# A change to a kernel

A Trainium2 kernel in raw Bass. Each change is traced through the code before it is run; then its result is given, and at the end why.

## The inputs

The reference program's inputs, by name, type and shape:

~~~text
x: float32 [4, 56, 56, 128]
L0_conv_ln1_w: float32 [128]
L0_conv_ln1_b: float32 [128]
L0_conv_w_qkv: float32 [128, 384]
L0_conv_b_qkv: float32 [384]
L0_conv_rpb: float32 [4, 49]
L0_conv_w_proj: float32 [128, 128]
L0_conv_b_proj: float32 [128]
L0_conv_ln2_w: float32 [128]
L0_conv_ln2_b: float32 [128]
L0_conv_w_fc1: float32 [128, 512]
L0_conv_b_fc1: float32 [512]
L0_conv_w_fc2: float32 [512, 128]
L0_conv_b_fc2: float32 [128]
L1_attn_Wq: float32 [128, 128]
L1_attn_bq: float32 [128]
L1_attn_Wk: float32 [128, 128]
L1_attn_bk: float32 [128]
L1_attn_Wv: float32 [128, 128]
L1_attn_bv: float32 [128]
L1_ffn_sigma: float32 [16]
L1_ffn_phi: float32 [4096, 16]
L1_ffn_M_u: float32 [4, 3, 128, 128]
L1_ffn_M_phi_plus: float32 [4, 16, 128, 128]
L1_ffn_M_phi_minus: float32 [4, 16, 128, 128]
L1_ffn_log_weights: float32 [4]
L1_ffn_gumbel: float32 [4]
~~~

## The kernel

This version passes the check below. Parts that the changes do not touch are left out, as marked.

~~~python
import concourse.bass as bass
from concourse import mybir
from concourse.alu_op_type import AluOpType as ALU
from contextlib import ExitStack
import numpy as np
F32 = mybir.dt.float32
BF16 = mybir.dt.bfloat16
I32 = mybir.dt.int32
ACT = mybir.ActivationFunctionType
NB, T, C, NH, HD = 4, 3136, 128, 4, 32
G = 98
NJ = 8
# ... lines 13 to 16 left out
FC, NCH, SLOTS = 28, 28, 784
TERMS = [(0, 0), (0, 1), (1, 0), (0, 2), (1, 1), (2, 0), (1, 2)]
KT = 16 * len(TERMS) + 6
NT = 49
LEAD = 9
# ... lines 22 to 29 left out
        self.buf, self.at = buf, 0
# ... lines 31 to 43 left out
def spread_steps(plan, at, *events):
    plan.setdefault(at, []).extend(events)
def order_ab():
    early, late = {}, {}
    for b in range(NB):
        for J in range(NJ):
# ... lines 50 to 58 left out
            if J == NJ - 1:
# ... lines 60 to 62 left out
                for i in range(NJ):
# ... lines 64 to 66 left out
                    if b == 0 and i % 4 == 3:
                        spread_steps(early, a1 + 4, ("x_again", i // 4))
    p = LEAD + NT * 3 + 1
    spread_steps(late, p, ("p_load", 0))
    spread_steps(late, p + 2, ("p_pick", 0))
    for c in range(5):
        spread_steps(late, p + 4 + 5 * c, ("p_mix", c))
        spread_steps(late, p + 7 + 5 * c, ("p_split", c))
    spread_steps(late, p + 30, ("p_root", 0))
# ... lines 76 to 81 stand in the diff
        n = u - LEAD
        if u == 3:
# ... lines 84 to 87 left out
        for lag, k in ((5, "out"), (4, "keep"), (3, "v_load")):
# ... lines 89 to 110 left out
def last_block(i):
    return min(NJ - 1, (8 * i + 10) // 7)
# ... lines 113 to 119 stand in the diff
        self.psum = D["psum"]
        self.XR = sb("XR", [G, 3 * NJ, 512])
# ... lines 122 to 137 left out
        self.rs = z.part([NB * NJ, 4], G)
        self.nw = [z.part([4, 4], G) for _ in range(8)]
# ... lines 140 to 155 left out
        self.mp, self.mm, self.dif = (A[:, 1024 + 512 * i:1536 + 512 * i] for i in range(3))
        self.mo = [A[:, 2560 + 256 * i:2816 + 256 * i].bitcast(BF16) for i in range(2)]
        self.vp = [A[:, 784 * i:784 * i + 784].bitcast(BF16) for i in range(3)]
        self.vd = K0[0:G, 0:1792].rearrange("p (a x) -> p a x", a=8)
        self.ph = K0[0:G, 1792:2816].rearrange("p (a m k) -> p a m k", a=8, m=4)
# ... lines 161 to 166 stand in the diff
        return self.row(g).rearrange("j (m c) -> j m c", m=4)
    def bank(self, e, k, n, f=0):
# ... lines 169 to 176 left out
    def tensor(self, e):
        S = self.S
        po, pC = self.psum[6], self.psum[7]
        for k, n in self.order:
# ... lines 181 to 198 left out
            elif k == "scores":
                b, i, jx = n // NT, n // 7 % 7, n % 7
                if jx == 0:
                    e.wait_ge(S["spread"], n // 7 + 1)
                    e.wait_ge(S["k"], NJ * b + last_block(i) + 1)
                if n >= 2:
                    e.wait_ge(S["lmax"], n - 1)
# ... lines 206 to 219 left out
            elif k == "out":
# ... lines 221 to 225 left out
                vc, pt = self.VC[n % 4], self.PT[n % 3]
# ... lines 227 to 232 left out
            elif k == "m_proj":
                b, J = n // NJ, n % NJ
# ... lines 235 to 242 left out
            elif k == "m_turn":
                e.wait_ge(S["xnm"], n + 1)
                self.turn_rows(e, self.bank(e, k, n), self.XNm).then_inc(S["tm"], 1)
# ... lines 246 to 259 left out
            elif k == "m_cov":
                b, J = n // NJ, n % NJ
# ... lines 262 to 282 left out
            elif k == "a_apply":
                p = self.bank(e, k, n)
                e.wait_ge(S["xta"], n + 1)
                e.wait_ge(S["kvw"], 2 * (n // NJ) + 2)
                for m in range(4):
# ... lines 288 to 293 stand in the diff
                e.wait_ge(S["d_vd"], 16 * (n + 1))
                for a in range(8):
                    ins = e.matmul(p[:, 0:224], self.ph[:, a, :, :], self.vd[:, a, :], start=a == 0, stop=a == 7)
                ins.then_inc(S["vmul"], 1)
    def scalar(self, e):
        S, col = self.S, self.col
        for k, n in self.order:
# ... lines 301 to 318 left out
            elif k == "q_query":
                b, J = n // NJ, n % NJ
# ... lines 321 to 328 left out
            elif k == "q_key":
                b, J = n // NJ, n % NJ
                if J == 0 and b < 2:
                    e.wait_ge(S["kzero"], b + 1)
                if J == 0 and b >= 2:
                    e.wait_ge(S["scores"], NT * (b - 1))
# ... lines 335 to 375 left out
            elif k == "a_kv":
                e.wait_ge(S["cov"], NJ * n + NJ)
                if n:
                    e.wait_ge(S["addkv"], NJ * n)
                e.activation(self.kv[:, 0, :], self.psum[7][:, 0:128], ACT.Copy)
                e.activation(self.kv[:, 4, 0:1], self.psum[7][:, 128:129], ACT.Copy).then_inc(S["kvc"], 1)
            elif k == "a_turn":
# ... lines 383 to 386 left out
                e.activation(self.XTa[n % 2], p[:, 0:392], ACT.Copy).then_inc(S["xta"], 1)
            elif k == "p_pick":
                e.wait_ge(S["pz"], 1)
                e.activation(self.tm[:, 4:8], self.tm[:, 0:4], ACT.Exp, accum_out=self.tm[:, 17:18]).then_inc(S["pexp"], 1)
            elif k == "p_split":
                for par in range(2 if n < 4 else 1):
                    src, wide = (self.mp, self.dif)[par] if n < 4 else self.mm, 512 if n < 4 else 384
                    for i in range(3):
# ... lines 395 to 397 left out
                        else:
                            e.wait_ge(S["resid"], 2 * (2 * n + par) + i)
                        if t >= 2:
                            e.wait_ge(S[f"d_mo{t % 2}"], 16 * (t // 2))
                        e.activation(self.mo[t % 2][:, 0:wide], src[:, 0:wide], ACT.Copy).then_inc(S["cast"], 1)
            elif k == "p_root":
                for i in range(2):
                    if i == 0:
                        e.wait_ge(S["d_phi"], 16 * 12)
# ... lines 407 to 412 stand in the diff
                    e.wait_ge(S["root"], 2)
                else:
                    e.wait_ge(S["vcut"], n)
# ... lines 416 to 422 stand in the diff
            ins = v.bn_stats(self.st[:, m, :], self.row(g)[:, 128 * m:128 * m + 128])
        ch.tick(ins)
# ... lines 425 to 433 left out
        v.tensor_scalar(self.rs[:, g, :].bitcast(I32), w[:, 1, :].bitcast(I32), -1, 0x5f3759df,
                        ALU.mult, ALU.add).then_inc(self.S[f"var{k}"], 1)
    def normed(self, v, g, x):
        for m in range(4):
            ins = v.tensor_scalar(x[:, m, 0:128], self.row(g)[:, 128 * m:128 * m + 128],
# ... lines 439 to 445 stand in the diff
            elif k == "q_stats":
                if n < 24 and n % NJ == 0:
                    v.wait_ge(S[f"d_x{n // NJ}"], 16)
# ... lines 449 to 451 left out
            elif k == "q_value":
# ... lines 453 to 458 left out
                v.tensor_tensor(self.VS[n % 2].rearrange("j (m c) -> j m c", m=4), p[0:G, :].rearrange("j (m c) -> j m c", m=4),
                                self.rowb[0:G, 0:1, :].broadcast_to([G, 4, 128]), ALU.add).then_inc(S["v"], 1)
            elif k == "smax":
# ... lines 462 to 472 left out
                ins.then_inc(S["lmax"], 1)
# ... lines 474 to 519 left out
            elif k == "a_sum":
# ... lines 521 to 524 left out
                v.tensor_tensor(kv[:, 3, :], kv[:, 3, :], p[:, 0:128], ALU.add).then_inc(S["kvs"], 1)
# ... lines 526 to 532 left out
            elif k == "a_apply":
# ... lines 534 to 536 left out
                v.tensor_tensor(self.row(n), self.row(n), p[0:G, :], ALU.add).then_inc(S["t2"], 1)
                v.wait_ge(S["t2"], n + 1)
                self.moments(v, 3, n)
            elif k == "a_unorm":
# ... lines 541 to 543 left out
                self.normed(v, n, self.XNu[n % 2]).then_inc(S["xnu"], 1)
# ... lines 545 to 548 left out
            elif k == "p_split":
                for par in range(2 if n < 4 else 1):
                    src, wide = (self.mp, self.dif)[par] if n < 4 else self.mm, 512 if n < 4 else 384
                    for i in range(2):
                        t = 3 * (2 * n + par) + i
                        v.wait_ge(S["cast"], t + 1)
                        v.tensor_tensor(src[:, 0:wide], src[:, 0:wide], self.mo[t % 2][:, 0:wide], ALU.subtract).then_inc(S["resid"], 1)
            elif k == "p_root":
                sg = self.sg
                for i in range(2):
# ... lines 559 to 564 left out
                    ch.tick(v.tensor_tensor(sg[:, 3:4], sg[:, 3:4], s, ALU.mult))
                    v.wait_ge(ch.sem, ch.n)
# ... lines 567 to 572 stand in the diff
                    v.wait_ge(S["d_mo0"], 16 * 14)
                    v.wait_ge(S["d_mo1"], 16 * 13)
                v.wait_ge(S["vf"], n + 1)
                ch.tick(v.tensor_copy(self.vp[0][:, cs], self.vf))
                for i in (1, 2):
                    v.wait_ge(ch.sem, ch.n)
                    ch.tick(v.tensor_tensor(self.vf, self.vf, self.vp[i - 1][:, cs], ALU.subtract))
                    v.wait_ge(ch.sem, ch.n)
                    ins = v.tensor_copy(self.vp[i][:, cs], self.vf)
                    if i == 1:
# ... lines 583 to 589 stand in the diff
        v.wait_ge(ch.sem, ch.n)
        ch.tick(v.reduce_max(tm[:, 16:17], z, mybir.AxisListType.X))
        v.wait_ge(ch.sem, ch.n)
        v.tensor_scalar(z, z, tm[:, 16:17], None, ALU.subtract).then_inc(S["pz"], 1)
        v.wait_ge(S["pexp"], 1)
        ch.tick(v.reciprocal(tm[:, 18:19], tm[:, 17:18]))
# ... lines 596 to 616 left out
    def mix(self, v, c):
        S, w = self.S, self.D["wsel"]
        for half, dst in enumerate((self.mp, self.mm) if c < 4 else (self.mm,)):
# ... lines 620 to 622 left out
            for i in range(4):
# ... lines 624 to 630 left out
                else:
                    ins = v.scalar_tensor_tensor(dst[:, 0:wide], self.ML[ld % 2][:, 0:wide], w[:, i:i + 1], dst[:, 0:wide],
                                                 ALU.mult, ALU.add)
                ins.then_inc(S["mixed"], 1)
        if c < 4:
            if c:
                v.wait_ge(S["cast"], 6 * c)
            v.wait_ge(S["mixed"], 10 * c + 8)
            v.tensor_tensor(self.dif, self.mp, self.mm, ALU.subtract).then_inc(S["mixed"], 1)
# ... lines 640 to 646 stand in the diff
            q.wait_ge(ch.sem, ch.n)
            ch.tick(q.tensor_tensor(w[:, 2, :], w[:, 2, :], w[:, 0, :], ALU.mult))
            q.wait_ge(ch.sem, ch.n)
            ch.tick(q.tensor_scalar(w[:, 2, :], w[:, 2, :], -0.5, 1.5, ALU.mult, ALU.add))
# ... lines 651 to 655 left out
        if k == 0:
            m_ = self.mv[:, g, :, 0]
            ch.tick(q.tensor_tensor(m_, m_, y, ALU.mult))
            q.wait_ge(ch.sem, ch.n)
# ... lines 660 to 666 stand in the diff
                q.memset(self.XNc[:, :, 128:129], 1.0).then_inc(S["one0"], 1)
                q.memset(self.SB[0], 0.0).then_inc(S["zero"], 1)
# ... lines 669 to 685 left out
            elif k == "spread":
                b, i = n // 7, n % 7
                q.wait_ge(S["q"], NJ * b + (8 * i + 7) // 7 + 1 if i < 6 else NJ * b + NJ)
# ... lines 689 to 692 left out
                src = self.qT[b % 2].rearrange("c (r w) -> c r w", w=56)[:, 8 * i:8 * i + 8, :].rearrange(
# ... lines 694 to 703 left out
            elif k == "m_proj":
# ... lines 705 to 707 left out
                q.tensor_tensor(self.rows(n), self.rows(n), self.rowb[0:G, 1:2, :].broadcast_to([G, 4, 128]),
                                ALU.add).then_inc(S["addp"], 1)
                self.inverse_root(q, 1, n)
            elif k == "m_norm":
                q.wait_ge(S["xnm"], n + 1)
                q.tensor_tensor(self.rows(n), self.rows(n), self.rowb[0:G, 2:3, :].broadcast_to([G, 4, 128]),
                                ALU.add).then_inc(S["addf"], 1)
# ... lines 715 to 719 left out
            elif k == "a_norm":
                q.wait_ge(S["xna"], n + 1)
                q.wait_ge(S["kvw"], 2 * (n // NJ) + 2)
                q.tensor_tensor(self.rows(n), self.rows(n), self.kv[0:G, 4:5, :].broadcast_to([G, 4, 128]),
                                ALU.add).then_inc(S["addkv"], 1)
            elif k == "a_apply":
                self.inverse_root(q, 3, n)
            elif k == "p_load":
                q.wait_ge(S["scores"], 3 * NT)
                q.memset(self.sg, 1.0)
                q.memset(self.ph, 0.0).then_inc(S["pset"], 1)
# ... lines 731 to 736 stand in the diff
            "(J r) w c -> (J r w c)", r=7).rearrange("(J j x) -> j J x", J=NJ, j=G)[:, J0:J1, :])
    n_rest = 16 * (2 + 4 + 5 + 3 + 3)
    def setup(self, e, part):
        S, D, col = self.S, self.D, self.col
        zero = self.SB[0].rearrange("p a b -> p (a b)")
        biasD = D["biasD"]
        if part == 0:
            self.load_x(e, 0, 0, NJ).then_inc(S["d_x0"], 16)
# ... lines 745 to 751 left out
        elif part == 1:
            e.wait_ge(S["d_big"], 16)
            for h in range(NH):
                for qi in range(8):
                    dst = bass.AP(biasD.tensor, h * 12544 + qi * 1582, [[197, 8], [14, 7], [1, 7]])
                    src = bass.AP(D["rpb"].tensor, h * 49, [[0, 8], [7, 7], [1, 7]])
                    e.dma_start(dst, src).then_inc(S["d_rpb"], 16)
# ... lines 759 to 768 left out
        else:
            self.load_x(e, 1, 0, NJ).then_inc(S["d_x1"], 16)
# ... lines 771 to 781 left out
            self.load_x(e, 2, 0, NJ).then_inc(S["d_x2"], 16)
    def sync(self, e):
        S, D = self.S, self.D
        for k, n in self.order:
            if k == "setup":
                self.setup(e, n)
            elif k == "q_value":
                b, J = n // NJ, n % NJ
# ... lines 790 to 792 left out
            elif k == "v_load":
# ... lines 794 to 800 left out
                if n >= 4:
                    e.wait_ge(S["pv"], n - 3)
                for c in range(2):
                    e.dma_start(self.VC[n % 4][:, c, :], D["Vd"][b, 8 * i + 7 * c:8 * i + 7 * c + 7, 8 * jx:8 * jx + 14, :]
                                ).then_inc(S[f"d_vc{n % 4}"], 16)
# ... lines 806 to 812 stand in the diff
                e.dma_start(D["Un"][b, G * J:G * J + G, :].rearrange("j (m c) -> j m c", m=4),
                            self.XNu[n % 2][:, :, 0:128]).then_inc(S[f"d_un{n % 2}"], 16)
            elif k == "x_again":
                e.wait_ge(S["d_t2a" if n == 0 else "d_t2b"], 64)
                self.load_x(e, 3, 4 * n, 4 * n + 4).then_inc(S[f"d_x{3 + n}"], 16)
            elif k == "p_load":
                e.wait_ge(S["scores"], 3 * NT)
                e.dma_start(self.lg[:, 0:4], row_of(D["log_w"])).then_inc(S["d_pick"], 16)
                e.dma_start(self.lg[:, 4:8], row_of(D["gumbel"])).then_inc(S["d_pick"], 16)
                e.dma_start(self.mk, D["c_msk"].rearrange("(o i) j -> o i j", o=1).broadcast_to([128, 4, 8])).then_inc(S["d_pick"], 16)
                e.wait_ge(S["pset"], 1)
                for q in range(4):
                    e.dma_start(self.sg[32 * q:32 * q + 16, 0:1], col_of(D["sigma"])).then_inc(S["d_phi"], 16)
                phv = D["phi"][0:3136].rearrange("(a j m) k -> j a m k", j=G, m=4)
                for a in range(8):
                    e.dma_start(self.ph[:, a, :, 0:16], phv[:, a]).then_inc(S["d_phi"], 16)
            elif k == "p_mix":
                flat = lambda a: a.rearrange("k d e -> (k d e)").rearrange("(p x) -> p x", p=128)
                for half, M in enumerate((D["M_pp"], D["M_pm"]) if n < 4 else (D["M_u"],)):
                    for i in range(4):
# ... lines 833 to 838 left out
                        src = flat(M[i])[:, 512 * n:512 * n + 512] if n < 4 else flat(M[i])
                        e.dma_start(self.ML[ld % 2][:, 0:512 if n < 4 else 384], src).then_inc(S[f"d_ml{ld % 2}"], 16)
            elif k == "p_split":
                for par in range(2 if n < 4 else 1):
                    for i in range(3):
                        t = 3 * (2 * n + par) + i
                        e.wait_ge(S["cast"], t + 1)
                        if n < 4:
                            dst = D["Mbf"][par, i].rearrange("k x -> (k x)").rearrange("(p x) -> p x", p=128)[:, 512 * n:512 * n + 512]
# ... lines 848 to 853 stand in the diff
                e.dma_start(self.vd, D["c_vdft"][:, :, 224 * n:224 * n + 224]).then_inc(S["d_vd"], 16)
            elif k == "p_store":
                e.wait_ge(S["vcut"], 7)
                for i, (_, v) in enumerate(TERMS):
                    for q in range(4):
                        e.dma_start(D["VbD"][q % 2, 16 * i:16 * i + 16, :, 56 * (q // 2):56 * (q // 2) + 56],
                                    self.vp[v][32 * q:32 * q + 16, :].rearrange("k (c x) -> k c x", c=NCH)).then_inc(S["d_vb"], 16)
FRONT_SIGNALS = ("""
    big one0 zero kzero qbias bias spread scores lmax prob pn turn keep pv orow
    tq xnq xtq qmm q kmm k vmm v proj x1 addp xnm addf tm xtm fc1 hid fc2 x2 xnc cov
    kvc kv1 kvmm kvb kv2 kvsum kvs kvw xna ta xta app addkv t2 xnu
# ... lines 865 to 871 stand in the diff
        self.D, self.S, self.f = D, S, front
        XR, W = front.XR, front.W
        self.psum = D["psum"]
        self.F = XR[:, 8:24, :].rearrange("p a b -> p (a b)")[:, 0:6272].rearrange("p (c a x) -> p c a x", c=2, a=4)
        self.U = [v.rearrange("d (s m r) -> d s m r", m=4, r=2)
                  for v in (front.kP[1].rearrange("p a b -> p (a b)")[:, 0:3136], front.qT[1][:, :])]
        w = Carver(W)
        self.UA, self.UR, self.EV, self.OD = ([w.part([4, 256], G) for _ in range(2)] for _ in range(4))
        self.rev = D["rev"]
    def slot(self, i):
        return self.psum[(2, 3, 4, 6)[i % 4]]
    def wait_slot(self, e, i):
        if i >= 4:
            w, r = (i - 4) // 10, (i - 4) % 10
            if r < 2:
# ... lines 887 to 958 stand in the diff
        self.Gm = sb("Gm", [128, 2, 112, 128])
        self.V = [sb(f"V{i}", [KT, 2, 112], BF16) for i in range(2)]
        self.TW = [sb(f"TW{i}", [128, 3, FC]) for i in range(2)]
        self.UL = sb("UL", [128, NB, FC, 8])
# ... lines 963 to 967 left out
    def order():
        out = [("load", 0, 0)] + [("filter", 0, i) for i in range(32)]
        for s in range(2 * NCH):
            ch, par = s // 2, s % 2
# ... lines 972 to 989 left out
    def tensor(self, e):
        S = self.S
        e.wait_ge(S["zb"], 1)
        for k, s, i in self.order():
            ch, par = s // 2, s % 2
            if k == "filter":
                t = 32 * s + i
                if i == 0:
                    if s == 0:
                        e.wait_ge(S["d_m"], 16 * 18)
# ... lines 1000 to 1028 left out
    def evict_filter(self, e, s, i):
        src = self.psum[(32 * s + i) % 4].rearrange("d (e x) -> d x e", x=128)[:, 0:112, :]
# ... lines 1031 to 1036 left out
        ch = s // 2
# ... lines 1038 to 1043 left out
    def scalar(self, e):
        S = self.S
        for k, s, i in self.order():
            if k == "filter" and i % 2 == 0:
                dst, src = self.evict_filter(e, s, i)
                e.activation(dst, src, ACT.Copy).then_inc(S["gm_act"], 1)
            elif k == "sums" and s % 2 and i in (7, 13):
                dst, src = self.evict_sums(e, s, i // 4)
                e.activation(dst, src, ACT.Copy).then_inc(S["ys_act"], 1)
    def vector(self, v):
        S = self.S
        for k, s, i in self.order():
            if k == "filter" and i % 2:
                dst, src = self.evict_filter(v, s, i)
                v.tensor_copy(dst, src).then_inc(S["gm_dve"], 1)
            elif k == "sums" and s % 2 and i in (3, 11):
# ... lines 1060 to 1066 stand in the diff
                continue
            u, u7, w, tmp = self.UL, self.U7[c % 2], self.TW[c % 2], self.tmp
# ... lines 1069 to 1093 left out
    def sync(self, e):
        S, D = self.S, self.D
        for k, c, _ in self.order():
            if k == "load":
                if c >= 2:
                    e.wait_ge(S["gmm"], 64 * (c - 1))
                    e.wait_ge(S["u7"], c - 1)
                e.dma_start(self.V[c % 2][:, :, :], D["VbD"][:, :, c, :].rearrange("a k x -> k a x")).then_inc(S[f"d_v{c % 2}"], 16)
                e.dma_start(self.TW[c % 2][:, :, :], D["c_tw"][:, FC * c:FC * c + FC].rearrange("(o a) s -> o a s", o=1
                            ).broadcast_to([128, 3, FC])).then_inc(S[f"d_tw{c % 2}"], 16)
                if c:
                    e.wait_ge(S["u7"], c)
                e.dma_start(self.UL.rearrange("d b s x -> d b (s x)"), D["Ud"][:, :, FC * 8 * c:FC * 8 * c + FC * 8]
                            ).then_inc(S["d_ul"], 16)
            elif k == "store":
                e.wait_ge(S["ys_act"], 2 * c + 2)
                e.wait_ge(S["ys_dve"], 2 * c + 2)
                for x in range(4):
                    e.dma_start(D["Yd"][FC * c:FC * c + FC].rearrange("(g s) r x -> s r g x", s=4)[x],
                                self.YS[32 * x:32 * x + 32, :, :]).then_inc(S["d_y"], 16)
            elif k == "ahead":
                e.wait_ge(S["gmm"], 64 * NCH)
                e.wait_ge(S["d_y"], 64 * (NCH - 1))
                for a in range(7):
                    load_y(e, D, D["YL0"], a, 0, 0).then_inc(S["d_yl0"], 16)
            elif k == "inverse":
                e.dma_start(D["IV"], D["c_inv"]).then_inc(S["d_iv"], 16)
        e.wait_ge(S["d_y"], 64 * NCH)
        load_y(e, D, D["YL0"], 7, 0, 0).then_inc(S["d_yl0"], 16)
FILTER_SIGNALS = "zb gmm gm_act gm_dve u7 sums ys_act ys_dve d_m d_v0 d_v1 d_tw0 d_tw1 d_ul d_y d_yl0 d_yl1 d_iv".split()
def load_y(e, D, yl, a, b, pp):
    src = D["Yd"][G * a:G * a + G].rearrange("s (p r b) x -> s b p r x", r=2, b=4)[:, b, 2 * pp:2 * pp + 2]
    return e.dma_start(yl[:, a], src)
class Inverse:
    def __init__(self, nc, ctx, D, S):
        self.D, self.S = D, S
# ... lines 1130 to 1137 left out
    def rows(self, A, n, k):
        b, pp = n // 2, n % 2
        return A[b, 392 * k:392 * k + 392, 256 * pp:256 * pp + 256].rearrange("(a p) x -> p a x", p=G)
# ... lines 1141 to 1150 left out
    def tensor(self, e):
        S, D = self.S, self.D
        e.wait_ge(S["d_iv"], 16)
        for t in range(33):
            n, jt = t // 4, t % 4
            if t < 32:
                i = self.bank("sum", t)
                self.wait_bank(e, i)
                p = self.psum[i % 8]
                for c in range(2):
                    for a in range(8):
                        if a in (0, 4) and c == 0 and jt == 0:
                            e.wait_ge(S["yc"], 2 * n + a // 4 + 1)
                        k = (a >= 4) ^ c
                        ins = e.matmul(p[0:G, 256 * c:256 * c + 256], D["IV"][:, c, a, G * jt:G * jt + G],
                                       self.YC[n % 2][:, int(k), a], start=a == 0, stop=a == 7)
                ins.then_inc(S["idft"], 1)
            if t:
                i = self.bank("turn", t - 1)
                self.wait_bank(e, i)
                e.wait_ge(S["tdif"], t)
                e.matmul(self.psum[i % 8][0:G, 0:256], D["rev"][:, :], self.TT[(t - 1) % 2][:, 1], start=True, stop=True
                         ).then_inc(S["tmm"], 1)
    def scalar(self, e):
        S = self.S
        for t in range(32):
            e.wait_ge(S["idft"], t + 1)
            if t >= 2:
                e.wait_ge(S["tsum"], t - 1)
            e.activation(self.S2[t % 2][:, :], self.psum[self.bank("sum", t) % 8][0:G, 256:512], ACT.Copy).then_inc(S["half"], 1)
    def combine(self, v, n, part):
        S, h, k = self.S, part // 2, part % 2
# ... lines 1183 to 1188 left out
        ins = v.tensor_tensor(yc[:, k, hs], yl[:, hs, :, 0, q:q + 128], yl[:, hs, :, 1, 128 - q:256 - q], op)
# ... lines 1190 to 1195 left out
    def vector(self, v):
        S, w = self.S, self.D["wsel"]
        for part in range(4):
            self.combine(v, 0, part)
        for t in range(33):
            n, jt = t // 4, t % 4
            if t < 32:
                p, tt = self.psum[self.bank("sum", t) % 8], self.TT[t % 2]
                v.wait_ge(S["half"], t + 1)
                if t >= 2:
                    v.wait_ge(S["tmm"], t - 1)
                v.tensor_tensor(tt[:, 1], p[0:G, 0:256], self.S2[t % 2][:, :], ALU.subtract).then_inc(S["tdif"], 1)
                v.tensor_tensor(tt[:, 0], p[0:G, 0:256], self.S2[t % 2][:, :], ALU.add).then_inc(S["tsum"], 1)
            if t:
                m, jm = (t - 1) // 4, (t - 1) % 4
                rn = self.RN[m % 2]
                v.wait_ge(S["tmm"], t)
                v.scalar_tensor_tensor(rn[:, 1, 3 - jm], self.psum[self.bank("turn", t - 1) % 8][0:G, 0:256],
                                       w[0:G, 15 - jm:16 - jm], rn[:, 1, 3 - jm], ALU.mult, ALU.add).then_inc(S["turned"], 1)
            if t < 32:
                rn = self.RN[n % 2]
                if jt == 0:
                    v.wait_ge(S[f"d_rn{n % 2}"], 32 * (n // 2 + 1))
                v.wait_ge(S["tsum"], t + 1)
                v.scalar_tensor_tensor(rn[:, 0, jt], tt[:, 0], w[0:G, 8 + jt:9 + jt], rn[:, 0, jt], ALU.mult, ALU.add).then_inc(S["kept"], 1)
                if n + 1 < 8:
                    self.combine(v, n + 1, jt)
    def sync(self, e):
        S, D = self.S, self.D
        for a in range(8):
            load_y(e, D, self.YL[1], a, 0, 1).then_inc(S["d_yl1"], 16)
        for k in range(2):
            e.dma_start(self.RN[0][:, k], self.rows(D["T2"], 0, k)).then_inc(S["d_rn0"], 16)
        for n in range(8):
            if n + 2 < 8:
                e.wait_ge(S["yc"], 2 * n + 2)
                for a in range(8):
                    load_y(e, D, self.YL[n % 2], a, (n + 2) // 2, n % 2).then_inc(S[f"d_yl{n % 2}"], 16)
            if n + 1 < 8:
                if n >= 1:
                    e.wait_ge(S[f"d_o{(n + 1) % 2}"], 32 * ((n - 1) // 2 + 1))
                for k in range(2):
                    e.dma_start(self.RN[(n + 1) % 2][:, k], self.rows(D["T2"], n + 1, k)).then_inc(S[f"d_rn{(n + 1) % 2}"], 16)
            e.wait_ge(S["turned"], 4 * n + 4)
            e.wait_ge(S["kept"], 4 * n + 4)
            for k in range(2):
                e.dma_start(self.rows(self.out, n, k), self.RN[n % 2][:, k]).then_inc(S[f"d_o{n % 2}"], 16)
# ... lines 1243 to 1260 stand in the diff
        banks = ctx.enter_context(nc.psum_tensor("banks", [128, 8 * 512], F32))
        zone = ctx.enter_context(nc.sbuf_tensor("zone", [128, 16384], F32))
        D = dict(x=x, ln1_w=ln1_w, ln1_b=ln1_b, w_qkv=w_qkv, b_qkv=b_qkv, rpb=rpb, w_proj=w_proj, b_proj=b_proj,
                 ln2_w=ln2_w, ln2_b=ln2_b, w_fc1=w_fc1, b_fc1=b_fc1, w_fc2=w_fc2, b_fc2=b_fc2,
                 Wq=Wq, bq=bq, Wk=Wk, bk=bk, Wv=Wv, bv=bv, sigma=sigma, phi=phi, M_u=M_u, M_pp=M_pp, M_pm=M_pm,
                 log_w=log_w, gumbel=gumbel, c_id=c_id, c_fwd=c_fwd, c_vdft=c_vdft, c_tw=c_tw, c_inv=c_inv,
                 c_ar=c_ar, c_msk=c_msk, c_rev=c_rev, out=out, zone=zone,
                 Vd=dr("Vd", [NB, PW, PW, C]), biasD=dr("biasD", [NH, 64, 196]), T2=dr("T2", [NB, SLOTS, 512]),
                 Un=dr("Un", [NB, SLOTS, 512]), Ud=dr("Ud", [128, NB, SLOTS * 8]), Yd=dr("Yd", [SLOTS, 32, 256]),
                 Mbf=dr("Mbf", [2, 3, 16, 16384], BF16), MUd=dr("MUd", [3, 3, 16384], BF16),
                 VbD=dr("VbD", [2, KT, NCH, 112], BF16), psum=[banks[:, 512 * i:512 * i + 512] for i in range(8)],
                 wsel=ctx.enter_context(nc.sbuf_tensor("wsel", [128, 24], F32)),
                 rev=ctx.enter_context(nc.sbuf_tensor("rev", [G, G], F32)),
                 IV=zone[0:G, 8192:14464].rearrange("p (c a x) -> p c a x", c=2, a=8),
                 YL0=zone[0:G, 0:8192].rearrange("p (a q r x) -> p a q r x", a=8, q=2, r=2))
# ... lines 1276 to 1316 stand in the diff
            filters.scalar(act)
            filters.vector(dve)
            filters.gpsimd(pool)
            filters.sync(sp)
            for e in (pe, act, dve, pool):
                e.drain().then_inc(S["filter_end"], 1)
            for e in (pe, act, dve, pool, sp):
                e.wait_ge(S["filter_end"], 4)
# ... lines 1325 to 1331 left out
def tables():
    NP_, J = 1568, 784
    even = np.arange(0, 784, 2)
    odd = np.arange(1, 784, 2)
    slots = np.concatenate([even, odd])
    j = np.arange(392)[:, None] + 0.5
    th = lambda a, f: 2 * np.pi * a * f / NP_
    fe, fo = even[None, :].astype(float), odd[None, :].astype(float)
    fi = fe.copy()
    fi[0, 0] = 784.0
    Fe = np.concatenate([np.cos(th(j, fe)), -np.sin(th(j, fo))], 1)
    Fo = np.concatenate([np.cos(th(j, fo)), -np.sin(th(j, fi))], 1)
    fwd = np.stack([Fe, Fo], 0).reshape(2, 4, 98, 784).transpose(2, 0, 1, 3)
    jj = np.arange(784)[:, None].astype(float)
    fs = slots[None, :].astype(float)
    V = np.empty((784, 784, 2))
    V[:, :, 0] = np.cos(th(jj, fs))
    V[:, :, 1] = -np.sin(th(jj, fs))
    V[:, 0, 1] = np.cos(th(jj[:, 0], 784.0))
    vdft = V.reshape(8, 98, 1568).transpose(1, 0, 2)
    tc, ts = np.cos(th(1.0, slots)), np.sin(th(1.0, slots))
    tci = tc.copy()
    tci[0] = -1.0
    tw = np.stack([tc, ts, tci])
    w = np.full(784, 2.0)
    w[0] = 1.0
    jr = np.arange(392)[None, :] + 0.5
    ev, od = slots[:392, None].astype(float), slots[392:, None].astype(float)
    wc = w[:392, None] / NP_
    evi = ev.copy()
    evi[0, 0] = 784.0
    C1 = np.concatenate([wc * np.cos(th(jr, ev)), -2.0 / NP_ * np.sin(th(jr, od))])
    C2 = np.concatenate([-wc * np.sin(th(jr, evi)), 2.0 / NP_ * np.cos(th(jr, od))])
    inv = np.stack([C1, C2], 0).reshape(2, 8, 98, 392).transpose(2, 0, 1, 3)
    f = lambda a: np.ascontiguousarray(a, dtype=np.float32)
    return f(fwd), f(vdft), f(tw), f(inv)
# ... lines 1368 to 1394 left out
~~~

## The check

Each version is built for the chip and then run in the instruction-level simulator with its race detector on. The run must end, and the outputs must be finite and agree with the reference within bounds. A version can fail by a data race, a semaphore race, a deadlock, NaN or inf, wrong values, a read of memory that it has not written, or a refusal by the build. The simulator fills memory that was never written with NaN and refuses most reads of bytes that still belong to an earlier tile.

## Change 1, to the kernel above

~~~diff
--- before.py
+++ after.py
@@ -76,6 +76,18 @@
     for c in range(7):
         spread_steps(late, p + 32 + 3 * c, ("p_vdft", c))
     spread_steps(late, p + 54, ("p_store", 0))
+    f = LEAD + NT * 4 + 13
+    spread_steps(late, f - 1, ("f_tables", 0), ("f_load", 0), ("f_load", 1))
+    jobs = [(w, i) for w in range(2 * NB) for i in range(10)]
+    for at, (w, i) in enumerate(jobs):
+        u = f + 5 + at // 5 if w < 6 else f + 20 + at // 5
+        if i == 0 and 0 < w < 7:
+            spread_steps(late, u if w < 5 else f + 20, ("f_load", w + 1))
+        if w == 6 and i == 0:
+            spread_steps(late, f + 20, ("w_load", 0))
+        spread_steps(late, u, ("f_turn", 2 * w + i) if i < 2 else ("f_dft", 8 * w + i - 2))
+        if w % 2 and i in (5, 9):
+            spread_steps(late, u, ("f_store", w - 1 + (i == 9)))
     last = max(max(early), max(late))
     order = [("setup", 0)]
     for u in range(last + 1):
@@ -113,7 +125,7 @@
 class Front:
     def __init__(self, nc, ctx, D, S, chains):
         self.D, self.S = D, S
-        self.vc, self.gc = chains["dve"], chains["pool"]
+        self.dve_steps, self.pool_steps = chains["dve"], chains["pool"]
         self.order = order_ab()
         self.banks = bank_table(self.order)
         sb = lambda name, shape, dt=F32: ctx.enter_context(nc.sbuf_tensor(name, shape, dt))
@@ -161,6 +173,7 @@
         self.vf = K0[:, 2816:3040]
         self.lg, self.tm, self.sg = K0[:, 3040:3048], K0[:, 3080:3104], K0[:, 3104:3108]
         self.mk = K0[:, 3048:3080].rearrange("p (i j) -> p i j", i=4)
+        self.spec = Spectrum(D, S, self)
     def row(self, g):
         return self.XR[:, g % (3 * NJ), :]
     def rows(self, g):
@@ -288,6 +301,8 @@
                     ins = e.matmul(p[0:G, 128 * m:128 * m + 128], self.XTa[n % 2][:, G * m:G * m + G], self.kv[:, 2, :],
                                    start=True, stop=True)
                 ins.then_inc(S["app"], 1)
+            elif k in ("f_turn", "f_dft"):
+                self.spec.tensor(e, k, n)
             elif k == "p_vdft":
                 p = self.bank(e, k, n)
                 e.wait_ge(S["d_phi"], 16 * 12)
@@ -407,6 +422,8 @@
                     else:
                         e.wait_ge(S["root"], 1)
                     e.activation(self.sg[:, i + 1:i + 2], self.sg[:, i:i + 1], ACT.Sqrt).then_inc(S["sqrt"], 1)
+            elif k == "f_dft":
+                self.spec.scalar(e, k, n)
             elif k == "p_vdft":
                 e.wait_ge(S["vmul"], n + 1)
                 if n == 0:
@@ -416,7 +433,7 @@
                 p = self.psum[(0, 1, 5)[self.banks[k, n, 0][0]]]
                 e.activation(self.vf, p[:, 0:224], ACT.Copy, scale=self.sg[:, 2:3]).then_inc(S["vf"], 1)
     def moments(self, v, k, g):
-        ch, w = self.vc, self.nw[2 * k + g % 2]
+        ch, w = self.dve_steps, self.nw[2 * k + g % 2]
         if g >= 2:
             v.wait_ge(self.S[f"rstd{k}"], g - 1)
         for m in range(4):
@@ -439,7 +456,7 @@
                                   self.mv[:, g, m, 0:1], self.rs[:, g, m:m + 1], ALU.subtract, ALU.mult)
         return ins
     def vector(self, v):
-        S, ch = self.S, self.vc
+        S, ch = self.S, self.dve_steps
         for k, n in self.order:
             if k == "setup" and n == 0:
                 v.wait_ge(S["one0"], 1)
@@ -567,6 +584,8 @@
                     ch.tick(v.tensor_tensor(r, r, sg[:, 3:4], ALU.add))
                     v.wait_ge(ch.sem, ch.n)
                     v.tensor_scalar(r, r, 0.5, None, ALU.mult).then_inc(S["root"], 1)
+            elif k == "f_turn":
+                self.spec.vector(v, k, n)
             elif k == "p_vdft":
                 cs = slice(224 * n, 224 * n + 224)
                 if n == 0:
@@ -583,7 +602,7 @@
                         ch.tick(ins)
                 ins.then_inc(S["vcut"], 1)
     def pick(self, v):
-        S, ch, w, lg, tm, mk = self.S, self.vc, self.D["wsel"], self.lg, self.tm, self.mk
+        S, ch, w, lg, tm, mk = self.S, self.dve_steps, self.D["wsel"], self.lg, self.tm, self.mk
         z, y, eq, h = tm[:, 0:4], tm[:, 4:8], tm[:, 8:12], tm[:, 12:16]
         v.wait_ge(S["d_pick"], 48)
         ch.tick(v.tensor_tensor(z, lg[:, 0:4], lg[:, 4:8], ALU.add))
@@ -640,7 +659,7 @@
             v.wait_ge(S["mixed"], 10 * c + 9)
             v.tensor_tensor(self.mp, self.mp, self.mm, ALU.add).then_inc(S["mixed"], 1)
     def inverse_root(self, q, k, g):
-        ch, w, y = self.gc, self.nw[2 * k + g % 2], self.rs[:, g, :]
+        ch, w, y = self.pool_steps, self.nw[2 * k + g % 2], self.rs[:, g, :]
         q.wait_ge(self.S[f"var{k}"], g + 1)
         for i in range(3):
             ch.tick(q.tensor_tensor(w[:, 2, :], y, y, ALU.mult))
@@ -660,7 +679,7 @@
             ins = q.tensor_scalar(m_, m_, -1.0, None, ALU.mult)
         ins.then_inc(self.S[f"rstd{k}"], 1)
     def gpsimd(self, q):
-        S, ch = self.S, self.gc
+        S, ch = self.S, self.pool_steps
         for k, n in self.order:
             if k == "setup" and n == 0:
                 q.memset(self.biasN, BIG).then_inc(S["big"], 1)
@@ -731,6 +750,17 @@
             elif k == "p_store":
                 for par in range(2):
                     q.dma_start(self.D["VbD"][par, 112:118], self.D["c_ar"][par]).then_inc(S["d_ar"], 16)
+    def load_weights(self, e):
+        S, D = self.S, self.D
+        M = D["zone"][:, :].bitcast(BF16).rearrange("p (a x) -> p a x", a=2)
+        e.wait_ge(S["xnu"], NB * NJ)
+        e.wait_ge(S["d_mo0"], 16 * 14)
+        e.wait_ge(S["d_mo1"], 16 * 13)
+        for par in range(2):
+            for k, (m, _) in enumerate(TERMS):
+                e.dma_start(M[16 * k:16 * k + 16, par, :], D["Mbf"][par, m]).then_inc(S["d_m"], 16)
+            for r, tap in ((112, par), (115, 2)):
+                e.dma_start(M[r:r + 3, par, :], D["MUd"][:, tap, :]).then_inc(S["d_m"], 16)
     def load_x(self, e, b, J0, J1):
         s0 = NJ * (b % 3)
         return e.dma_start(self.XR[:, s0 + J0:s0 + J1, :], self.D["x"][b].rearrange(
@@ -806,7 +836,7 @@
             elif k == "a_apply":
                 b, J = n // NJ, n % NJ
                 e.wait_ge(S["t2"], n + 1)
-                e.dma_start(D["T2"][b, G * J:G * J + G, :], self.row(n)).then_inc(S["d_t2a" if n < 4 else "d_t2b" if n < 8 else "d_t2"], 16)
+                e.dma_start(D["T2"][b, G * J:G * J + G, :], self.row(n)).then_inc(S["d_t2a" if n < 4 else "d_t2b" if n < 8 else "d_t2" if n < 24 else "d_t2c"], 16)
             elif k == "a_unorm":
                 b, J = n // NJ, n % NJ
                 e.wait_ge(S["xnu"], n + 1)
@@ -848,6 +878,10 @@
                         else:
                             dst = D["MUd"][i].rearrange("k x -> (k x)").rearrange("(p x) -> p x", p=128)
                         e.dma_start(dst, self.mo[t % 2][:, 0:512 if n < 4 else 384]).then_inc(S[f"d_mo{t % 2}"], 16)
+            elif k in ("f_tables", "f_load", "f_store"):
+                self.spec.sync(e, k, n)
+            elif k == "w_load":
+                self.load_weights(e)
             elif k == "p_vdft":
                 if n:
                     e.wait_ge(S["vmul"], n)
@@ -865,7 +899,7 @@
     var0 var1 var2 var3 rstd0 rstd1 rstd2 rstd3
     pset pz pexp mixed cast resid sqrt root vmul vf vcut
     d_x0 d_x1 d_x2 d_x3 d_x4 d_first d_bv d_big d_rpb d_zero d_bias d_rest d_vs0 d_vs1 d_vc0 d_vc1 d_vc2 d_vc3
-    d_t2 d_t2a d_t2b d_un0 d_un1 d_pick d_phi d_ml0 d_ml1 d_mo0 d_mo1 d_vd d_vb d_ar
+    d_t2 d_t2a d_t2b d_t2c d_un0 d_un1 d_pick d_phi d_ml0 d_ml1 d_mo0 d_mo1 d_vd d_vb d_ar
 """).split()
 class Spectrum:
     def __init__(self, D, S, front):
@@ -887,72 +921,86 @@
                 e.wait_ge(self.S["evod"], 2 * w + r + 1)
             else:
                 e.wait_ge(self.S["fu"], 8 * w + r - 1)
-    def tensor(self, e, jobs):
+    def tensor(self, e, k, n):
         S = self.S
-        for w in jobs:
-            if w == 0:
+        if k == "f_turn":
+            w, a = n // 2, n % 2
+            if n == 0:
                 e.wait_ge(S["d_fwd"], 32)
-            e.wait_ge(S[f"d_u{w % 2}"], 32 * (w // 2 + 1))
-            for a in (0, 2):
-                i = 10 * w + a // 2
-                self.wait_slot(e, i)
-                p = self.slot(i)
-                for k in range(2):
-                    ins = e.matmul(p[0:G, 256 * k:256 * k + 256], self.rev[:, :], self.UR[w % 2][:, 3 - a - k, :], start=True, stop=True)
-                ins.then_inc(S["revmm"], 1)
-            e.wait_ge(S["evod"], 2 * w + 2)
-            for j in range(8):
-                blk, m, c = j // 4, j // 2 % 2, j % 2
-                half, src = c ^ blk, (self.EV, self.OD)[c][w % 2]
-                self.wait_slot(e, 10 * w + 2 + j)
-                p = self.slot(10 * w + 2 + j)
-                for a in range(4):
-                    ins = e.matmul(p[:, 0:392], src[:, a, 128 * m:128 * m + 128],
-                                   self.F[:, c, a, 392 * half:392 * half + 392], start=a == 0, stop=a == 3)
-                ins.then_inc(S["dft"], 1)
-    def scalar(self, e, jobs):
+                e.wait_ge(S["lmax"], NB * NT)
+                e.wait_ge(S["keep"], NB * NT)
+                e.wait_ge(S["orow"], 7 * NB)
+            if a == 0:
+                e.wait_ge(S[f"d_u{w % 2}"], 32 * (w // 2 + 1))
+            self.wait_slot(e, 10 * w + a)
+            p = self.slot(10 * w + a)
+            for x in range(2):
+                ins = e.matmul(p[0:G, 256 * x:256 * x + 256], self.rev[:, :], self.UR[w % 2][:, 3 - 2 * a - x, :], start=True, stop=True)
+            ins.then_inc(S["revmm"], 1)
+        elif k == "f_dft":
+            w, j = n // 8, n % 8
+            blk, m, c = j // 4, j // 2 % 2, j % 2
+            half, src = c ^ blk, (self.EV, self.OD)[c][w % 2]
+            if j == 0:
+                e.wait_ge(S["evod"], 2 * w + 2)
+            self.wait_slot(e, 10 * w + 2 + j)
+            p = self.slot(10 * w + 2 + j)
+            for a in range(4):
+                ins = e.matmul(p[:, 0:392], src[:, a, 128 * m:128 * m + 128], self.F[:, c, a, 392 * half:392 * half + 392],
+                               start=a == 0, stop=a == 3)
+            ins.then_inc(S["dft"], 1)
+    def scalar(self, e, k, n):
         S = self.S
-        for w in jobs:
-            mp = w % 2
-            for j in range(8):
-                blk, m, c = j // 4, j // 2 % 2, j % 2
-                if mp == 0 and j % 4 == 0 and w >= 2:
-                    e.wait_ge(S[f"d_ud{blk}"], 16 * (w // 2))
-                e.wait_ge(S["dft"], 8 * w + j + 1)
-                e.activation(self.U[blk][:, :, 2 * mp + m, c ^ blk], self.slot(10 * w + 2 + j)[:, 0:392], ACT.Copy).then_inc(S["fu"], 1)
-    def vector(self, v, jobs):
+        if k == "f_dft":
+            w, j = n // 8, n % 8
+            blk, m, c = j // 4, j // 2 % 2, j % 2
+            if w % 2 == 0 and j % 4 == 0 and w >= 2:
+                e.wait_ge(S[f"d_ud{blk}"], 16 * (w // 2))
+            e.wait_ge(S["dft"], n + 1)
+            e.activation(self.U[blk][:, :, 2 * (w % 2) + m, c ^ blk], self.slot(10 * w + 2 + j)[:, 0:392], ACT.Copy).then_inc(S["fu"], 1)
+    def vector(self, v, k, n):
         S = self.S
-        for w in jobs:
-            v.wait_ge(S[f"d_u{w % 2}"], 32 * (w // 2 + 1))
-            if w >= 2:
-                v.wait_ge(S["dft"], 8 * (w - 1))
-            for a in (0, 2):
-                v.wait_ge(S["revmm"], 2 * w + a // 2 + 1)
-                pv = self.slot(10 * w + a // 2)[0:G, :].rearrange("p (a x) -> p a x", a=2)
-                v.tensor_tensor(self.EV[w % 2][:, a:a + 2, :], self.UA[w % 2][:, a:a + 2, :], pv, ALU.add)
-                v.tensor_tensor(self.OD[w % 2][:, a:a + 2, :], self.UA[w % 2][:, a:a + 2, :], pv, ALU.subtract).then_inc(S["evod"], 1)
-    def tables(self, e):
+        if k == "f_turn":
+            w, a = n // 2, n % 2
+            if a == 0:
+                v.wait_ge(S[f"d_u{w % 2}"], 32 * (w // 2 + 1))
+                if w >= 2:
+                    v.wait_ge(S["dft"], 8 * (w - 1))
+            v.wait_ge(S["revmm"], n + 1)
+            pv = self.slot(10 * w + a)[0:G, :].rearrange("p (a x) -> p a x", a=2)
+            v.tensor_tensor(self.EV[w % 2][:, 2 * a:2 * a + 2, :], self.UA[w % 2][:, 2 * a:2 * a + 2, :], pv, ALU.add)
+            v.tensor_tensor(self.OD[w % 2][:, 2 * a:2 * a + 2, :], self.UA[w % 2][:, 2 * a:2 * a + 2, :], pv, ALU.subtract
+                            ).then_inc(S["evod"], 1)
+    def sync(self, e, k, n):
         S, D = self.S, self.D
-        e.wait_ge(S["d_t2"], 16 * 24)
-        e.dma_start(self.rev[:, :], D["c_rev"]).then_inc(S["d_fwd"], 16)
-        e.dma_start(self.F, D["c_fwd"]).then_inc(S["d_fwd"], 16)
-    def load(self, e, w):
-        b, mp = w // 2, w % 2
-        rows = lambda k: self.D["Un"][b, 392 * k:392 * k + 392, 256 * mp:256 * mp + 256].rearrange("(a p) x -> p a x", p=G)
-        if w >= 2:
-            e.wait_ge(self.S["evod"], 2 * (w - 2) + 2)
-        e.dma_start(self.UA[w % 2], rows(0)).then_inc(self.S[f"d_u{w % 2}"], 16)
-        e.dma_start(self.UR[w % 2], rows(1)).then_inc(self.S[f"d_u{w % 2}"], 16)
-    def store(self, e, w):
-        b = w // 2
-        for blk in range(2):
-            e.wait_ge(self.S["fu"], 8 * w + 4 * blk + 4)
-            e.dma_start(self.D["Ud"][:, b, 3136 * blk:3136 * blk + 3136], self.U[blk].rearrange("d s m r -> d (s m r)")
-                        ).then_inc(self.S[f"d_ud{blk}"], 16)
+        if k == "f_tables":
+            e.wait_ge(S["d_t2"], 16 * 16)
+            e.wait_ge(S["xnu"], 24)
+            e.dma_start(self.rev[:, :], D["c_rev"]).then_inc(S["d_fwd"], 16)
+            e.dma_start(self.F, D["c_fwd"]).then_inc(S["d_fwd"], 16)
+        elif k == "f_load":
+            b, mp = n // 2, n % 2
+            rows = lambda x: D["Un"][b, 392 * x:392 * x + 392, 256 * mp:256 * mp + 256].rearrange("(a p) x -> p a x", p=G)
+            if n == 0:
+                e.wait_ge(S["pv"], NB * NT)
+                e.wait_ge(S["d_un0"], 16 * 12)
+                e.wait_ge(S["d_un1"], 16 * 12)
+            if n == 6:
+                e.wait_ge(S["d_un0"], 16 * 16)
+                e.wait_ge(S["d_un1"], 16 * 16)
+            if n >= 2:
+                e.wait_ge(S["evod"], 2 * (n - 2) + 2)
+            e.dma_start(self.UA[n % 2], rows(0)).then_inc(S[f"d_u{n % 2}"], 16)
+            e.dma_start(self.UR[n % 2], rows(1)).then_inc(S[f"d_u{n % 2}"], 16)
+        elif k == "f_store":
+            b, blk = n // 2, n % 2
+            e.wait_ge(S["fu"], 16 * b + 8 + 4 * blk + 4)
+            e.dma_start(D["Ud"][:, b, 3136 * blk:3136 * blk + 3136], self.U[blk].rearrange("d s m r -> d (s m r)")
+                        ).then_inc(S[f"d_ud{blk}"], 16)
 SPECTRUM_SIGNALS = "d_fwd d_u0 d_u1 d_ud0 d_ud1 revmm evod dft fu".split()
 class Filters:
     def __init__(self, nc, ctx, D, S, chains):
-        self.D, self.S, self.gc = D, S, chains["pool"]
+        self.D, self.S, self.pool_steps = D, S, chains["pool"]
         sb = lambda name, shape, dt=F32: ctx.enter_context(nc.sbuf_tensor(name, shape, dt))
         self.psum = D["psum"]
         self.M = D["zone"][:, :].bitcast(BF16)[0:KT].rearrange("p (a d e) -> p a e d", a=2, e=128)
@@ -1060,7 +1108,7 @@
                 dst, src = self.evict_sums(v, s, i // 4)
                 v.tensor_copy(dst, src).then_inc(S["ys_dve"], 1)
     def gpsimd(self, q):
-        S, ch = self.S, self.gc
+        S, ch = self.S, self.pool_steps
         q.memset(self.zb[:, :], 0.0).then_inc(S["zb"], 1)
         for k, c, _ in self.order():
             if k != "load":
@@ -1243,18 +1291,11 @@
         e.wait_ge(S["d_o0"], 32 * 4)
         e.wait_ge(S["d_o1"], 32 * 4)
 INVERSE_SIGNALS = "ycs yc idft half tdif tsum tmm turned kept d_rn0 d_rn1 d_o0 d_o1".split()
-def load_m(e, D, S):
-    M = D["zone"][:, :].bitcast(BF16).rearrange("p (a x) -> p a x", a=2)
-    for par in range(2):
-        for k, (m, _) in enumerate(TERMS):
-            e.dma_start(M[16 * k:16 * k + 16, par, :], D["Mbf"][par, m]).then_inc(S["d_m"], 16)
-        for r, tap in ((112, par), (115, 2)):
-            e.dma_start(M[r:r + 3, par, :], D["MUd"][:, tap, :]).then_inc(S["d_m"], 16)
 def program(nc, x, ln1_w, ln1_b, w_qkv, b_qkv, rpb, w_proj, b_proj, ln2_w, ln2_b, w_fc1, b_fc1, w_fc2, b_fc2,
             Wq, bq, Wk, bk, Wv, bv, sigma, phi, M_u, M_pp, M_pm, log_w, gumbel,
             c_id, c_fwd, c_vdft, c_tw, c_inv, c_ar, c_msk, c_rev, out):
     with ExitStack() as ctx:
-        names = FRONT_SIGNALS + SPECTRUM_SIGNALS + FILTER_SIGNALS + INVERSE_SIGNALS + ["front_end", "filter_end"]
+        names = FRONT_SIGNALS + SPECTRUM_SIGNALS + FILTER_SIGNALS + INVERSE_SIGNALS + ["filter_end"]
         S = {n: ctx.enter_context(nc.semaphore(n)) for n in names}
         chains = {n: Chain(ctx.enter_context(nc.semaphore(f"chain_{n}"))) for n in ("dve", "pool")}
         dr = lambda name, shape, dt=F32: nc.dram_tensor(name, shape, dt, kind="Internal").ap()
@@ -1276,41 +1317,16 @@
         pe, act, dve, pool, sp = nc.tensor, nc.scalar, nc.vector, nc.gpsimd, nc.sync
         with ExitStack() as c2:
             front = Front(nc, c2, D, S, chains)
-            spec = Spectrum(D, S, front)
             front.tensor(pe)
             front.scalar(act)
             front.vector(dve)
             front.gpsimd(pool)
             front.sync(sp)
             for e in (pe, act, dve, pool):
-                e.drain().then_inc(S["front_end"], 1)
-            for e in (pe, act, dve, pool, sp):
-                e.wait_ge(S["front_end"], 4)
-            spec.tensor(pe, range(8))
-            spec.scalar(act, range(8))
-            spec.vector(dve, range(8))
-            sp.wait_ge(S["d_un0"], 16 * 16)
-            sp.wait_ge(S["d_un1"], 16 * 16)
-            sp.wait_ge(S["d_t2a"], 64)
-            sp.wait_ge(S["d_t2b"], 64)
-            spec.tables(sp)
-            spec.load(sp, 0)
-            spec.load(sp, 1)
-            sp.wait_ge(S["d_mo0"], 16 * 14)
-            sp.wait_ge(S["d_mo1"], 16 * 13)
-            load_m(sp, D, S)
-            for w in range(8):
-                if w % 2:
-                    spec.store(sp, w)
-                if w + 2 < 8:
-                    spec.load(sp, w + 2)
-            sp.wait_ge(S["d_ud0"], 64)
-            sp.wait_ge(S["d_ud1"], 64)
-            sp.wait_ge(S["d_vb"], 16 * 28)
-            sp.wait_ge(S["d_ar"], 32)
-            for e in (pe, act, dve, pool):
                 e.wait_ge(S["d_ud0"], 64)
                 e.wait_ge(S["d_ud1"], 64)
+            for name, n in (("d_t2c", 128), ("d_vb", 16 * 28), ("d_ar", 32), ("d_ud0", 64), ("d_ud1", 64)):
+                sp.wait_ge(S[name], n)
         with ExitStack() as c2:
             filters = Filters(nc, c2, D, S, chains)
             filters.tensor(pe)
~~~

### Trace

1. The diff, in order.
- `order_ab`: adds `f_tables`, `f_load`, `f_turn`, `f_dft`, `f_store` and `w_load` to `late`.
- `Front`, `Filters`: `vc`/`gc` become `dve_steps`/`pool_steps`. `Spectrum` is now built inside `Front`.
- `load_weights`: replaces `load_m`. It writes `zone` and increments `d_m`.
- `a_apply` store: n >= 24 moves from `d_t2` to `d_t2c`.
- `Spectrum`: a body per event. It touches PSUM 2, 3, 4, 6, `UA/UR/EV/OD` in `W`, `F` in XR slots 8 and up, and `U` in `kP[1]`, `qT[1]`.
- `program`: `front_end` and its drains go. Final waits are on `d_ud0`, `d_ud1`, plus `d_t2c`, `d_vb`, `d_ar` on SP.

2. Schedule in numbers. `f = 9 + 196 + 13 = 218`. Tables and loads 0 and 1 stand at 217. Window w = 0 runs at 223 and 224, w = 1 at 225 and 226, w = 5 at 233 and 234. For w = 6, `at = 60` gives 238 + 12 = 250, and w = 7 ends at 253. `f_load` 2 stands at 225, 3 at 227, 4 at 229, 5 at 231; 6 and 7 stand at 238, followed by `w_load`. All eight loads exist once.

3. Can SP block on a load whose wait needs a later SP event? `f_load` 2 waits `evod >= 2`, from `f_turn` 0 and 1 at step 223, whose loads were issued at 217. `f_load` 7 waits `evod >= 12`, from w = 5 at 233. `f_load` 0 waits `pv >= 196`; with lag 5 the last `out` is at 9 + 195 + 5 = 209. These close. `f_load` 6 waits `d_un0`, `d_un1` at 256, so the last `a_unorm` must precede it in step 238. Most of the lines that place it (54 to 66) are left out, and nothing printed contradicts that order.

4. Does `f_tables` overwrite rows in use? `F` takes 6272 columns, XR slots 8 to 20. Slots 8 to 23 hold b = 1 and b = 2, rows n = 8 to 23; b = 3 sits in slots 0 to 7. Those sixteen rows are stored on `d_t2`, since n < 4 and n < 8 use `d_t2a` and `d_t2b`. `d_t2 >= 16 * 16` is now the full total of that semaphore, because n >= 24 increments `d_t2c`, so no partial completion can stand in. `xnu >= 24` covers the vector reads of `row` up to n = 23, and Pool's adds precede `a_apply`. It closes.

5. Is `d_un0 >= 16 * 12` met by different increments? Rows 0 to 23 give 12 on each parity. Rows of b = 3 might already be issued. The Trainium skill's DMA page warns that two DMAs in flight on one semaphore can fill a count early. `XNu[n % 2]` is a two-slot buffer, so writing row 24 has to wait for the store of row 22; the wait is in left-out lines 541 to 543. With it, row 24's store is issued only after 192 has been reached. The printed lines give no failure.

6. Window loads. `d_u{w%2} >= 32 * (w // 2 + 1)`: w = 0 needs 32, w = 2 needs 64, w = 7 needs 128. Load w waits for `evod` of w - 2. That count follows the vector engine's own `d_u` wait and `revmm`, which follows the tensor engine's wait and its reads of `UR`. Neither data nor semaphore overlaps. `EV/OD` of w wait for `dft >= 8(w - 1)`: for w = 2 that is 8, all of window 0's matmuls. For w = 7 it is 48, windows 0 to 5. Correct.

7. PSUM. Slot i is `(2, 3, 4, 6)[i % 4]`. The first four uses have no `wait_slot`; they follow the tensor engine's `lmax >= 196`, `keep >= 196` and `orow >= 28`, covering score reads, transposed probabilities and the `po` bank 6. The later mix of `m_*` and `a_*` events uses `self.bank`, whose printed map for `p_vdft` is (0, 1, 5), and `psum[7]`. Middle trip: w = 3, a = 0 gives i = 30, i - 4 = 26, so w' = 2, r = 6, a wait for `fu >= 16 + 5 = 21`, job j = 4 of w = 2 evicted. Right.

8. Are `kP[1]`, `qT[1]` free when ACT writes `U`? ACT waits `dft`, which comes after the tensor engine's `lmax >= 196` wait; all score matmuls of b = 3 have finished, and their `spread` inputs were read before them. The path side uses `K0` and `A`. `U` of w = 2 waits `d_ud0 >= 16` before j = 0 and `d_ud1 >= 16` before j = 4.

9. `f_store`. For w = 1, i = 5 gives n = 0 and a wait of `fu >= 12`, that is window 0 plus j = 0 to 3 of window 1. i = 9 gives n = 1, 16. For w = 7: n = 6 waits 60, n = 7 waits 64. Each store covers block `blk` of batch n // 2. Totals are 64 on each semaphore, matching the end waits.

10. Does `W` still serve the front when `UA/UR` are loaded? `pv >= 196` covers window inputs consumed by the last product. `EV/OD` additionally follow the three tensor-engine waits. The carving of `W` is left out, so a tail buffer of b = 3 there cannot be tested.

11. `load_weights` overwrites `zone`. It waits `xnu >= 32`, so row statistics, `kv` and weights have had their last readers. The DMA reads of `XNu` are covered because `f_load` 6, earlier on SP, waited for both `d_un` at 256. `Mbf` and `MUd` sources: 27 casts, 14 even and 13 odd, match `d_mo0` and `d_mo1`. DMAs number 2 * (7 + 2) = 18, as `16 * 18` asks.

12. The removed barrier. `Gm` likely overlays XR, which T2 stores of rows 24 to 31 may still read. ACT and DVE wait only `d_ud`. SP waits `d_t2c >= 128`, `d_vb` and `d_ar` before it loads `V`, and a filter matmul needs `V` before any eviction into `Gm`; its exact wait is left out. Pool's `zb` memset follows `d_ud`, hence `fu`, `dft` and `evod` of window 7, behind which earlier compute on the three other engines stands. The `vp` stores were likewise not waited for by Pool, but they were issued at 211, and the place of `zb` is left out.

13. Names. `Spectrum` reads `XR`, `W`, `psum`, `kP`, `qT` and is built on the last line of the constructor; `D["rev"]` exists. All printed `vc`/`gc` uses are renamed. No matmul, activation or vector operand changes in kind.

14. Forecast: no printed line gives a failure. The riskiest new access is the load of `F` over XR slots 8 to 20, closed by `d_t2 >= 16 * 16` and `xnu >= 24`. The residual risk is a race in `W` or at the phase change, or a stall at `f_load` 6. A pass is expected.

Verdict before the run: it passes the check (chance of passing: 71 in 100).

### Result

The version passed the check. It also gave the right result on a Trainium2 chip.

## Why change 1 passed

A near version failed with a data race:

~~~text
RaceCondition: Single-core race (core 0)
READ(VbD) without proper synchronization with prior op WRITE(VbD) that updates d_ar to 16, but this READ only waited on d_ar >= 0. Both are SDMA packets (numbered per (queue, engine) ring, over the whole run, in the order their producers registered them): prior is packets on SWDGE queue 0 (qPoolDynamic) engines 0,1,2,3,4,5,6,7,8,9,10,11,12,13,14,15 (#0 on engine 0); current is packets on HWDGE queue of SP (qSPDynamicHW) engines 0,1 (#724 on engine 0): different DMA queues, and nothing but a waited semaphore orders packets across queues. Remedy: wait the earlier DMA's semaphore before issuing t [cut]
[cut]
~~~

From that version to this one (the hunks that bear on the fault; 8 others are left out):

~~~diff
--- before.py
+++ after.py
@@ -1326,4 +1326,6 @@
                 e.wait_ge(S["d_ud0"], 64)
                 e.wait_ge(S["d_ud1"], 64)
+            for name, n in (("d_t2c", 128), ("d_vb", 16 * 28), ("d_ar", 32), ("d_ud0", 64), ("d_ud1", 64)):
+                sp.wait_ge(S[name], n)
         with ExitStack() as c2:
             filters = Filters(nc, c2, D, S, chains)
~~~

The easiest place to break was the hand-over to the filter phase. The change removes `front_end`, its drains and SP's old waits, and `Filters.sync` starts with a load of `V[0]` from `D["VbD"]` that has no wait of its own when `c` is 0.

Rows 112 to 117 of `VbD` are written by Pool: `q.dma_start(self.D["VbD"][par, 112:118], self.D["c_ar"][par])`, twice, so `d_ar` ends at 32. The remaining rows come from SP's 7 * 4 = 28 stores on `d_vb`. SP now waits both in full, with `d_t2c` at 8 * 16 = 128 and both `d_ud` at 64, in the loop ending `sp.wait_ge(S[name], n)`.

The near version lacked that loop; the 8 other hunks that differ are not printed and are stated not to bear on the fault. Its message names a READ of `VbD` on SP's queue against the Pool write, with `d_ar >= 0` waited. The reader is likely the `V` load. The message states the rule: "nothing but a waited semaphore orders packets across queues". The Trainium skill's DMA page says the same of two DMAs even on one queue. A race on `d_vb` or `d_t2c` alone is not run.

The trace in hindsight. The forecast was right. Step 12 decided it: SP waits `d_t2c`, `d_vb` and `d_ar` "before it loads `V`", which is what the near version lacked. It did not name Pool's rows 112:118, and step 14 ranked the load of `F` as riskier. 

Step 3 rested on left-out ordering lines, step 5 on the left-out wait before `XNu` is rewritten, and step 10 on the hidden carving of `W`. Step 11 assumed the hidden layout of `zone`. Step 12 guessed that `Gm` overlays XR and left the place of `zb` open. The pass shows no race or stall at these places in that run; it does not reveal the layouts.

To carry over. When a phase barrier is replaced by single waits, list each DMA write that the next phase's first loads read, with its queue, and check that the loading engine waits for the full count of each writer's semaphore.
